# A change to a kernel

A Trainium2 kernel in raw Bass. Each change is traced through the code before it is run; then its result is given, and at the end why.

## The inputs

From the reference program:

~~~python
kernel_name = 'mk_prb_d4_jaxref_r8_4963f0'
~~~

The reference program's inputs, by name, type and shape:

~~~text
L0_attn_hidden_states: float32 [2, 2048, 128]
L0_attn_in_proj_w: float32 [128, 512]
L0_attn_conv_w: float32 [256, 4]
L0_attn_conv_b: float32 [256]
L0_attn_x_proj_w: float32 [256, 96]
L0_attn_dt_proj_w: float32 [64, 256]
L0_attn_dt_proj_b: float32 [256]
L0_attn_dt_ln_w: float32 [64]
L0_attn_b_ln_w: float32 [16]
L0_attn_c_ln_w: float32 [16]
L0_attn_A_log: float32 [256, 16]
L0_attn_D_skip: float32 [256]
L0_attn_out_proj_w: float32 [256, 128]
L0_attn_input_ln_w: float32 [128]
L0_attn_pre_moe_ln_w: float32 [128]
L0_attn_gate_w: float32 [128, 512]
L0_attn_up_w: float32 [128, 512]
L0_attn_down_w: float32 [512, 128]
L0_ffn_gate_w: float32 [32, 128]
L0_ffn_expert_gate: float32 [32, 64, 128]
L0_ffn_expert_up: float32 [32, 64, 128]
L0_ffn_expert_down: float32 [32, 128, 64]
L0_ffn_shared_gate_w: float32 [64, 128]
L0_ffn_shared_up_w: float32 [64, 128]
L0_ffn_shared_down_w: float32 [128, 64]
L1_attn_attention_mask: int32 [4, 512]
L1_attn_Wk: float32 [128, 128]
L1_attn_bk: float32 [128]
L1_attn_Wka: float32 [128, 128]
L1_attn_bka: float32 [128]
L1_attn_Wv: float32 [128, 128]
L1_attn_bv: float32 [128]
L1_attn_gamma: float32 [128]
L1_attn_beta: float32 [128]
L1_ffn_router_w: float32 [128, 4]
L1_ffn_router_b: float32 [4]
L1_ffn_load_balancer: float32 [4]
L1_ffn_sw_w1: float32 [128, 512]
L1_ffn_sw_w3: float32 [128, 512]
L1_ffn_sw_w2: float32 [512, 128]
L1_ffn_me_eq_w: float32 [128, 128]
L1_ffn_me_eq_b: float32 [128]
L1_ffn_me_wv: float32 [128, 128]
L1_ffn_me_bv: float32 [128]
L1_ffn_me_wo: float32 [128, 128]
L1_ffn_me_bo: float32 [128]
L1_ffn_me_c1w: float32 [128, 256]
L1_ffn_me_c1b: float32 [256]
L1_ffn_me_c2w: float32 [256, 128]
L1_ffn_me_c2b: float32 [128]
L1_ffn_ce_syn_w: float32 [128, 128]
L1_ffn_ce_syn_b: float32 [128]
L1_ffn_ce_wv: float32 [128, 128]
L1_ffn_ce_bv: float32 [128]
L1_ffn_ce_wo: float32 [128, 128]
L1_ffn_ce_bo: float32 [128]
L1_ffn_ce_n1g: float32 [128]
L1_ffn_ce_n1b: float32 [128]
L1_ffn_ce_f1w: float32 [128, 256]
L1_ffn_ce_f1b: float32 [256]
L1_ffn_ce_f2w: float32 [256, 128]
L1_ffn_ce_f2b: float32 [128]
L1_ffn_ce_n2g: float32 [128]
L1_ffn_ce_n2b: float32 [128]
L1_ffn_ce_gen_w: float32 [128, 128]
L1_ffn_ce_gen_b: float32 [128]
L1_ffn_ml_w1: float32 [128, 512]
L1_ffn_ml_b1: float32 [512]
L1_ffn_ml_w2: float32 [512, 128]
L1_ffn_ml_b2: float32 [128]
L2_attn_qkv_w: float32 [384, 128]
L2_attn_proj_w: float32 [128, 128]
L2_attn_proj_b: float32 [128]
L2_attn_curvature: float32 [1, 4, 1, 1]
L2_ffn_weight: float32 [128, 128]
L3_attn_Wq: float32 [128, 128]
L3_attn_bq: float32 [128]
L3_attn_Wk: float32 [128, 128]
L3_attn_bk: float32 [128]
L3_attn_Wv: float32 [128, 128]
L3_attn_bv: float32 [128]
L3_attn_Wo: float32 [128, 128]
L3_attn_bo: float32 [128]
L3_ffn_Wq: float32 [128, 512]
L3_ffn_Wkv: float32 [128, 1024]
L3_ffn_Ws: float32 [128, 8]
L3_ffn_Wo: float32 [8, 64, 128]
L3_ffn_bo: float32 [8, 128]
~~~

## The kernel

This version passes the check below. Parts that the changes do not touch are left out, as marked.

~~~python
from contextlib import ExitStack, contextmanager
import numpy as np
import concourse.bass as bass
from concourse import mybir
F32 = mybir.dt.float32
BF16 = mybir.dt.bfloat16
ALU = mybir.AluOpType
ACT = mybir.ActivationFunctionType
AX = mybir.AxisListType
B, S, D = 2, 2048, 128
T = B * S
CH = 512
NC = T // CH
CPB = S // CH
NT = T // 128
# ... lines 16 to 19 left out
        self.at, n = {}, 0
        for name, rows, cols in items:
# ... lines 22 to 25 left out
        o, rows, cols = self.at[name]
# ... lines 27 to 29 left out
        for name, (o, rows, cols) in self.at.items():
            out[0:rows, o:o + cols] = np.asarray(parts[name]).reshape(rows, cols)
        return out
PACKS = {
# ... lines 34 to 70 left out
    def sb(self, name, shape, dt=F32):
        return self.stack.enter_context(self.nc.sbuf_tensor(f"{self.name}_{name}", shape, dt))
    def ps(self, name, shape, dt=F32):
        return self.stack.enter_context(self.nc.psum_tensor(f"{self.name}_{name}", shape, dt))
    def sem(self, name):
        self.sems.append(self.nc.alloc_semaphore(f"{self.name}_{name}"))
        return self.sems[-1]
def wait(eng, sem, value, alone=None):
    eng.wait_ge(sem, value)
    if alone is not None:
        eng.sem_inc(alone, 1)
class Steps:
    def __init__(self, eng, sem):
        self.eng, self.sem, self.base, self.k = eng, sem, 0, 0
# ... lines 85 to 98 left out
        loaded = sc.sem("loaded")
        with nc.Block() as block:
            @block.sync
            def _(sp):
                for dst, src in pairs:
                    sp.dma_start(dst, src).then_inc(loaded, 16)
                sp.wait_ge(loaded, 16 * len(pairs))
# ... lines 106 to 111 left out
        ps = sc.ps("ps", [128, NC * CH])
# ... lines 113 to 115 left out
        act_waits, dve_waits = sc.sem("act_waits"), sc.sem("dve_waits")
# ... lines 117 to 119 left out
            def _(pe):
                if center:
                    with pe.Fori(0, NC) as c:
                        pe.matmul(cols(ps[0:mean_w.shape[1], :], c), mean_w, cols(src, c), start=True, stop=True).then_inc(mean_ready, 1)
                with pe.Fori(0, NC) as c:
                    wait(pe, squared, c + 1)
                    pe.matmul(cols(ps[0:mean_w.shape[1], :], c), mean_w, cols(sq, c), start=True, stop=True).then_inc(var_ready, 1)
# ... lines 127 to 157 left out
        ps = sc.ps("ps", [128, NC * CH])
        ready, act_done, dve_done = sc.sem("ready"), sc.sem("act_done"), sc.sem("dve_done")
        counts = {"act": 0, "dve": 0}
        before = []
# ... lines 162 to 219 left out
        w_ps, o_ps = sc.ps("w_ps", [128, 2, CH]), sc.ps("o_ps", [128, CH])
# ... lines 221 to 247 left out
            def _(act):
                with act.Fori(0, NC) as c:
                    for j, blk in enumerate(blocks):
                        wait(act, gate_ready, c * nb + (j + 1))
                        if j >= 2:
                            wait(act, hid_done, c * nb + (j - 1))
                        act.activation(g_sb[0:m[j], j % 2, :], g_ps[0:m[j], j % 2, :], blk["func"],
                                       bias=blk.get("bias", 0.0)).then_inc(act_done, 1)
# ... lines 256 to 298 left out
            def _(act):
                for n in range(2 * B):
                    wait(act, conv_done, n + 1)
                    y = xs[:, n // B, (n % B) * S:(n % B + 1) * S]
                    act.activation(y, y, ACT.Silu).then_inc(silu_done, 1)
# ... lines 304 to 334 left out
            def _(dve):
                for h in range(2):
                    for b in range(B):
                        wait(dve, ln_done, h * B + b + 1)
                        p, t = pre[:, h, b * S:(b + 1) * S], tmp[:, b * S:(b + 1) * S]
                        dve.scalar_tensor_tensor(out=p, in0=p, scalar=0.0, in1=t, op0=ALU.max, op1=ALU.add).then_inc(dve_done, 1)
# ... lines 341 to 354 left out
        alone, pool_waits = sc.sem("dve_waits"), sc.sem("pool_waits")
# ... lines 356 to 403 left out
            def _(pool):
                with pool.Fori(0, B * NSEG) as g:
                    with pool.Fori(0, D_STATE) as n:
                        wait(pool, c_copied, g * D_STATE + n + 2, pool_waits)
                        for k in range(2):
                            wait(pool, scanned, u(g, n, k) + 3, pool_waits)
                            wait(pool, hc_used, u(g, n, k) + 1, pool_waits)
                            pool.tensor_tensor(hC[:, k, :], h[:, k, :], c_sb[:, :], ALU.mult).then_inc(hc_ready, 1)
# ... lines 412 to 461 left out
    Scope.ended = []
# ... lines 463 to 468 left out
        ident_b = keep("ident_b", [128, 128], BF16)
        C = {k: PACKS["c"].view(ct, k) for k in PACKS["c"].at}
# ... lines 471 to 506 left out
def router_logits(pe, ps, src, w, n, biases=None, ones=None):
# ... lines 508 to 510 left out
        mm = pe.matmul(out, src[:, t * 128:(t + 1) * 128], w, start=True, stop=last)
# ... lines 512 to 528 left out
        ps = sc.ps("ps", [128, T], BF16)
# ... lines 530 to 545 left out
            def _(pe):
                pe.wait_ge(parts_done, 1)
                for q in range(NT // per):
                    for t in range(q * per, (q + 1) * per):
                        mm = pe.transpose(ps[0:3 * e, t * 128:(t + 1) * 128], parts[:, t, :], ident_b)
                    mm.then_inc(turned, 1)
def route_groups(nc, src, router, tri, w):
    groups, kept, k = 8, 4, 8
    with Scope(nc, "route0") as sc:
        score, work = sc.sb("score", [128, NT, NE0]), sc.sb("work", [128, NT, NE0])
# ... lines 556 to 558 left out
        ps = sc.ps("ps", [128, NT * NE0])
        own, logits_ready, scored = sc.sem("dve_step"), sc.sem("logits_ready"), sc.sem("scored")
# ... lines 561 to 563 left out
            def _(pe):
                router_logits(pe, ps, src, router, NE0).then_inc(logits_ready, 1)
            @block.scalar
            def _(act):
                act.wait_ge(logits_ready, 1)
                act.activation(score[:, :, :].rearrange("p t e -> p (t e)"), ps[:, :], ACT.Sigmoid).then_inc(scored, 1)
# ... lines 570 to 594 left out
        W = {k: p.view(wt, k) for k in p.at}
# ... lines 596 to 623 left out
def route_softmax(nc, src, router, biases, ones_row, tri, w):
    with Scope(nc, "route1") as sc:
# ... lines 626 to 628 left out
        ps = sc.ps("ps", [128, NT * NE1])
        own, logits_ready, shifted, exped = sc.sem("dve_step"), sc.sem("logits_ready"), sc.sem("shifted"), sc.sem("exped")
        with nc.Block() as block:
            @block.tensor
            def _(pe):
                router_logits(pe, ps, src, router, NE1, biases, ones_row).then_inc(logits_ready, 1)
            @block.scalar
            def _(act):
                act.wait_ge(shifted, 1)
                act.activation(ex[:, :, :], rank[:, :, :], ACT.Exp).then_inc(exped, 1)
# ... lines 639 to 652 left out
def weighted_sum(nc, name, x, consts, product, wT):
    n = len(consts) + 1
    with Scope(nc, name) as sc:
        w_ps, o_ps = sc.ps("w_ps", [128, n, CH]), sc.ps("o_ps", [128, CH])
        o_sb = sc.sb("o_sb", [128, CH])
# ... lines 658 to 662 left out
            def _(pe):
                with pe.Fori(0, NC) as c:
                    wait(pe, done, c + 1)
                    for k, s in enumerate([s for s, _ in consts] + [sel]):
                        mm = pe.matmul(w_ps[:, k, :], s, cols(wT, c), start=True, stop=True)
                    mm.then_inc(spread, 1)
                    pe.matmul(o_ps[:, :], lhsT, cols(src, c), start=True, stop=True).then_inc(out_ready, 1)
            @block.scalar
            def _(act):
                with act.Fori(0, NC) as c:
                    wait(act, out_ready, c + 1)
                    act.activation(o_sb[:, :], o_ps[:, :], ACT.Identity, bias=bias).then_inc(out_copied, 1)
# ... lines 675 to 686 left out
def linear_attention(nc, x, xn, C, W):
    with Scope(nc, "l1a") as sc:
        h, keys, values, e = (sc.sb(n, [128, T]) for n in ("h", "keys", "values", "e"))
# ... lines 690 to 698 left out
        ps = sc.ps("ps", [128, 8, CH])
# ... lines 700 to 744 left out
HEADS, HD = 16, 8
N_DOT, N_HYP = 6, 4
ST = S // 128
# ... lines 748 to 751 left out
        ps = sc.ps("ps", [128, NT * n])
# ... lines 753 to 755 left out
            def _(pe):
                for t in range(NT):
                    mm = pe.matmul(ps[:, t * n:(t + 1) * n], src[:, t * 128:(t + 1) * 128], w, start=True, stop=True)
                    if t % per == per - 1:
                        mm.then_inc(made, 1)
            @block.scalar
            def _(act):
                for q in range(NT // per):
                    act.wait_ge(made, q + 1)
                    act.activation(dst[:, q * per:(q + 1) * per, :],
                                   ps[:, q * CH:(q + 1) * CH].rearrange("p (t n) -> p t n", n=n), ACT.Copy).then_inc(copied, 1)
def head_inputs(nc, xn, W, cos, sin, jobs):
# ... lines 768 to 771 left out
    with Scope(nc, "hi") as sc:
# ... lines 773 to 786 left out
        with nc.Block() as block:
# ... lines 788 to 803 left out
            def _(act):
                def square(n):
                    act.wait_ge(rotated, n + 1)
                    if n >= 2:
                        act.wait_ge(summed, n - 1)
                    act.activation(sq[:, n % 2, :], a[:, n % 4, :], ACT.Square).then_inc(squared, 1)
                def time_of(n):
                    act.wait_ge(summed, n + 1)
# ... lines 812 to 886 left out
def store_rows(nc, name, m, n, dram, ident_b, negate):
    with Scope(nc, name) as sc:
        parts, rest = sc.sb("parts", [128, 3, n], BF16), sc.sb("rest", [128, n])
        turned_sb = sc.sb("turned", [128, 3, 2, 128], BF16)
        ps = sc.ps("ps", [128, 3, 2, 128], BF16)
        own, split, turned, copied, stored = (sc.sem(k) for k in ("dve_step", "split", "turned_", "copied", "stored"))
        pieces = [(o, min(128, n - o)) for o in range(0, n, 128)]
        with nc.Block() as block:
# ... lines 895 to 907 left out
            def _(pe):
                pe.wait_ge(split, 1)
                for q in range(3):
                    for k, (o, w) in enumerate(pieces):
                        mm = pe.transpose(ps[0:w, q, k, :], parts[:, q, o:o + w], ident_b)
                    mm.then_inc(turned, 1)
            @block.sync
            def _(sp):
                sp.wait_ge(copied, len(pieces))
                for q in range(3):
                    for k, (o, w) in enumerate(pieces):
                        sp.dma_start(dram[q, o:o + w, :], turned_sb[0:w, q, k, :]).then_inc(stored, 16)
                sp.wait_ge(stored, 48 * len(pieces))
Q_STACK, K_STACK = (0, 0, 0, 1, 1, 2), (0, 1, 2, 0, 1, 0)
NP = len(Q_STACK)
def load_stacks(sp, q_dst, k_dst, qd, kd, head, b, sem, rows=HD, at=0):
    tok = bass.ds(b * S, S)
    for dst, src in ((q_dst, qd), (k_dst, kd)):
# ... lines 926 to 979 stand in the diff
    SP_RING, P_RING = 3, 4
    with Scope(nc, name) as sc:
        q, k = sc.sb("q", [64 + rows, 2, S], BF16), sc.sb("k", [64 + rows, 2, S], BF16)
        vq = sc.sb("vq", [128, ST, 4, 32])
        P = sc.sb("P", [128, P_RING, 2, CH])
        o_sb = sc.sb("o_sb", [128, S])
        s_ps, o_ps = sc.ps("s_ps", [128, SP_RING, 2, CH]), sc.ps("o_ps", [128, CH])
        loaded, v_ready = sc.sem("loaded"), sc.sem("v_ready")
        scored, exped, summed = sc.sem("scored"), sc.sem("exped"), sc.sem("summed")
        o_copied, o_stored, pool_step = sc.sem("o_copied"), sc.sem("o_stored"), sc.sem("pool_step")
        alone, sp_waits = sc.sem("pool_waits"), sc.sem("sp_waits")
        n_dma = [0]
        ch = chain(sc, P, s_ps) if chain else None
        with nc.Block() as block:
            @block.sync
            def _(sp):
                with sp.Fori(0, pairs) as hp:
                    sp.wait_ge(summed, (hp + 1) * nh)
                    n_dma[0] = 0
                    for j in range(4):
                        at = slice(64 * (j % 2), 64 * (j % 2) + rows)
                        n_dma[0] += loads(sp, q[at, j // 2, :], k[at, j // 2, :], hp * 2 + j % 2, j // 2, loaded)
                    if ch:
                        n_dma[0] += ch["load"](sp, hp, loaded)
                    wait(sp, o_copied, hp * CPB + (CPB + 1), sp_waits)
                    for j in range(4):
                        head = hp * 2 + (j % 2 + head0)
                        tok = slice((j // 2) * S, (j // 2 + 1) * S)
                        sp.dma_start(o_dram[bass.ds(head * HD, HD), tok], o_sb[32 * j:32 * j + HD, :]).then_inc(o_stored, 16)
                        sp.dma_start(z_dram[bass.ds(head * HD, HD), tok], o_sb[32 * j + HD:32 * j + 2 * HD, :]).then_inc(o_stored, 16)
                    wait(sp, o_stored, (hp + 1) * 128, sp_waits)
            @block.gpsimd
            def _(pool):
                pool.memset(vq[:, :, :, :], 1.0).then_inc(pool_step, 1)
                pool.wait_ge(pool_step, 1)
                with pool.Fori(0, pairs) as hp:
                    wait(pool, summed, (hp + 1) * nh, alone)
                    for b in range(B):
                        src = values[:, b * ST:(b + 1) * ST, bass.ds(hp * 2 * HD + head0 * HD, 2 * HD)]
                        pool.tensor_copy(vq[:, :, 2 * b:2 * b + 2, 0:HD], src.rearrange("p t (v d) -> p t v d", v=2)).then_inc(v_ready, 1)
            @block.tensor
            def _(pe):
                pe.sem_inc(summed, nh)
                def score(hp, n):
                    qc, st, lo = STEPS[n // 2]
                    slot = n % SP_RING
                    pe.wait_ge(ch["freed"] if ch else exped, hp * nh + (n + 1 if n >= SP_RING else SP_RING))
                    diagonal = st >= 4 * qc
# ... lines 1028 to 1034 left out
                    mm.then_inc(scored, 1)
                def weigh(hp, n):
                    qc, st, lo = STEPS[n // 2]
                    pe.wait_ge(exped, hp * nh + (n + 1 + SP_RING))
                    if st == 0:
                        pe.wait_ge(o_copied, hp * CPB + (qc + 1))
# ... lines 1041 to 1044 left out
                    mm.then_inc(summed, 1)
                with pe.Fori(0, pairs) as hp:
                    pe.wait_ge(loaded, (hp + 1) * (16 * n_dma[0]))
                    pe.wait_ge(v_ready, hp * 2 + 2)
                    if ch:
                        ch["pe"](pe, hp, s_ps)
                    score(hp, 0)
                    score(hp, 1)
                    for n in range(0, nh, 2):
                        if n + 2 < nh:
                            score(hp, n + 2)
                            score(hp, n + 3)
                        weigh(hp, n)
                        weigh(hp, n + 1)
            @block.scalar
            def _(act):
                if ch:
                    ch["act"](act, pairs, nh, scored, exped, summed)
                    return
                act.sem_inc(exped, SP_RING)
                with act.Fori(0, pairs) as hp:
                    for n in range(nh):
                        lo = STEPS[n // 2][2]
                        act.wait_ge(scored, hp * nh + (n + 1))
                        act.wait_ge(summed, hp * nh + (n + 1 - P_RING + nh))
                        act.activation(P[:, n % P_RING, :, lo:CH], s_ps[:, n % SP_RING, :, lo:CH], ACT.Exp).then_inc(exped, 1)
            @block.vector
            def _(dve):
                dve.sem_inc(o_copied, 1)
                with dve.Fori(0, pairs) as hp:
                    def collect(qc):
                        dve.wait_ge(summed, hp * nh + (sum(2 * (4 * c + 4) for c in range(qc + 1)) + nh))
                        if qc == 0:
                            dve.wait_ge(loaded, (hp + 1) * (16 * n_dma[0]))
                        dve.tensor_copy(o_sb[:, qc * CH:(qc + 1) * CH], o_ps[:, :]).then_inc(o_copied, 1)
                    if ch:
                        ch["dve"](dve, hp, nh, scored, exped, collect)
# ... lines 1082 to 1087 stand in the diff
        kd = nc.dram_tensor("k_stack", (HEADS, NP, HD, T), BF16).ap()
        qtd = nc.dram_tensor("q_time", (N_HYP, NP, 1, T), BF16).ap()
        ktd = nc.dram_tensor("k_time", (N_HYP, NP, 1, T), BF16).ap()
        m_dot = nc.dram_tensor("m_dot", (3, B * N_DOT * ST, 128), BF16).ap()
        m_hyp = nc.dram_tensor("m_hyp", (3, B * N_HYP * ST, 128), BF16).ap()
        o_dram = nc.dram_tensor("o_sums", (128, T), F32).ap()
        z_dram = nc.dram_tensor("o_weights", (128, T), F32).ap()
        small(nc, "curv", [
            ("dve", lambda e: e.reciprocal(W["inv_c"], W["c"])),
            ("dve", lambda e: e.scalar_tensor_tensor(out=W["q_base"], in0=W["c"], scalar=W["hyp"], in1=W["q_base"],
                                                     op0=ALU.mult, op1=ALU.subtract)),
            ("dve", lambda e: e.tensor_scalar(W["q_base"], W["q_base"], -1.0, None, ALU.mult))])
        with Scope(nc, "l2p") as rot:
            cos, sin = rot.sb("cos", [128, S]), rot.sb("sin", [128, S])
            load(nc, "load_rot", [(cos[:, :], io["rot_cos"]), (sin[:, :], io["rot_sin"])])
            head_inputs(nc, xn, W, cos, sin, [
                dict(w=W["W" + n], ws=W["W" + n + "s"], base=W[n + "_base"], cosine=W[n + "_cos"], times_c=(n == "q"),
                     stack=stack, dram=dram, t_dram=tdram)
                for n, dram, tdram, stack in (("q", qd, qtd, Q_STACK), ("k", kd, ktd, K_STACK))])
        values = sc.sb("values", [128, NT, 128])
        token_major(nc, "proj_v", xn, W["Wv"], 128, values)
# ... lines 1109 to 1127 stand in the diff
            small(nc, "divide", [("dve", lambda e: e.reciprocal(z[:, :], z[:, :])),
# ... lines 1129 to 1144 stand in the diff
            ("act", lambda e: e.activation(t[:, :], m[:, :], ACT.Square)),
            ("act", lambda e: e.activation(t[:, :], t[:, :], ACT.Ln, bias=C["minus_one"])),
            ("act", lambda e: e.activation(t[:, :], t[:, :], ACT.Exp, scale=0.5)),
            ("dve", lambda e: e.tensor_tensor(m[:, :], m[:, :], t[:, :], ALU.add)),
            ("act", lambda e: e.activation(m[:, :], m[:, :], ACT.Ln))] + [
            ("dve", lambda e, h=h: e.tensor_scalar(per_head[:, h, :, :], per_head[:, h, :, :], W["hyp_root"][:, h:h + 1], 1e-6,
                                                   ALU.mult, ALU.add)) for h in range(N_HYP)] + [
            ("act", lambda e: e.activation(m[:, :], m[:, :], ACT.Ln)),
            ("act", lambda e: e.activation(m[:, :], m[:, :], ACT.Exp, scale=-1.0))])
        store_rows(nc, "hyp_rows", m[:, :], B * N_HYP * ST, m_hyp, ident_b, False)
        m_rows = m_hyp.rearrange("q (b h i) t -> q b h (i t)", b=B, h=N_HYP)
        def chain(sc2, P, s_ps):
            mr = sc2.sb("mr", [3, 4, S], BF16)
            mb = sc2.sb("mb", [128, CPB, 4, CH])
            a, u = sc2.sb("a", [128, 4, 2, CH]), sc2.sb("u", [128, 4, 2, CH])
            roots = sc2.sb("roots", [128, 2])
            freed, spread, m_done = sc2.sem("freed"), sc2.sem("spread"), sc2.sem("m_done")
            clipped, rooted, added, logged, shifted = (sc2.sem(n) for n in ("clipped", "rooted", "added", "logged", "shifted"))
            cosh_done, scaled = sc2.sem("arccosh"), sc2.sem("scaled")
            own_a, exp_raw = sc2.sem("act_step"), sc2.sem("exp_raw")
            RING = 3
            def load_m(sp, hp, sem):
                for j in range(4):
                    sp.dma_start(mr[:, j, :], m_rows[:, j // 2, bass.ds(hp * 2 + j % 2, 1), :].rearrange("q h t -> q (h t)")).then_inc(sem, 16)
                return 4
            def pe_part(pe, hp, s_ps):
                for qc in range(CPB):
                    for half in range(2):
                        n = qc * 2 + half
                        if n == 0:
                            pe.wait_ge(freed, hp * (2 * len(STEPS)) + RING)
                        if n >= RING:
                            pe.wait_ge(m_done, hp * 8 + (n - RING + 1))
                        for v in range(2):
                            mm = pe.matmul(s_ps[:, n % RING, v, :], C["ones_b"], mr[:, 2 * half + v, qc * CH:(qc + 1) * CH],
# ... lines 1180 to 1182 left out
            def dve_part(dve, hp, nh, scored, exped, collect):
                for n in range(8):
                    dve.wait_ge(spread, hp * 8 + (n + 1))
                    dve.tensor_copy(mb[:, n // 2, 2 * (n % 2):2 * (n % 2) + 2, :], s_ps[:, n % RING, :, :]).then_inc(m_done, 1)
                dve.wait_ge(m_done, hp * 8 + 8)
                def clip(n):
                    lo = STEPS[n // 2][2]
                    dve.wait_ge(scored, hp * nh + (n + 1))
                    dve.wait_ge(exp_raw, hp * nh + (n + 1))
                    dve.tensor_scalar(a[:, n % 4, :, lo:], s_ps[:, n % RING, :, lo:], least, None, ALU.max).then_inc(freed, 1)
                    dve.wait_ge(freed, hp * nh + (n + 1 + RING))
                    dve.tensor_tensor(u[:, n % 4, :, lo:], a[:, n % 4, :, lo:], a[:, n % 4, :, lo:], ALU.mult).then_inc(clipped, 1)
                def plus(n):
                    lo = STEPS[n // 2][2]
                    dve.wait_ge(rooted, hp * nh + (n + 1))
                    dve.tensor_tensor(u[:, n % 4, :, lo:], a[:, n % 4, :, lo:], u[:, n % 4, :, lo:], ALU.add).then_inc(added, 1)
                def scale(n):
                    lo = STEPS[n // 2][2]
                    dve.wait_ge(cosh_done, hp * nh + (n + 1))
# ... lines 1202 to 1205 left out
                def shift(n):
                    qc, _, lo = STEPS[n // 2]
                    half = n % 2
                    dve.wait_ge(logged, hp * nh + (n + 1))
                    dve.tensor_tensor(u[:, n % 4, :, lo:], u[:, n % 4, :, lo:], mb[:, qc, 2 * half:2 * half + 2, lo:],
                                      ALU.subtract).then_inc(shifted, 1)
                def hide(n):
                    qc, st, lo = STEPS[n // 2]
                    dve.wait_ge(exp_raw, hp * nh + (n + 5))
                    if st >= 4 * qc:
                        keep = masks["seen"].unsqueeze(1).to_broadcast([128, 2, 128])
                        dve.tensor_tensor(P[:, n % 4, :, lo:lo + 128], P[:, n % 4, :, lo:lo + 128], keep, ALU.mult).then_inc(exped, 1)
                    else:
                        dve.sem_inc(exped, 1)
# ... lines 1220 to 1235 left out
            def act_part(act, pairs, nh, scored, exped, summed):
                act.sem_inc(exped, RING)
                act.sem_inc(freed, RING)
                act.sem_inc(exp_raw, 4)
                act.preload_act_table_set("natural_log_exp_and_others")
                def root(hp, n):
                    lo = STEPS[n // 2][2]
                    at = u[:, n % 4, :, lo:]
                    act.wait_ge(clipped, hp * nh + (n + 1))
                    steps(act.activation(at, at, ACT.Ln, bias=C["minus_one"]))
                    act.activation(at, at, ACT.Exp, scale=0.5).then_inc(rooted, 1)
                def cosh(hp, n):
                    lo = STEPS[n // 2][2]
                    at = u[:, n % 4, :, lo:]
                    act.wait_ge(added, hp * nh + (n + 1))
                    act.activation(at, at, ACT.Ln).then_inc(cosh_done, 1)
                def score(hp, n):
                    lo = STEPS[n // 2][2]
                    at = u[:, n % 4, :, lo:]
                    act.wait_ge(scaled, hp * nh + (n + 1))
                    steps(act.activation(at, at, ACT.Ln))
                    act.activation(at, at, ACT.Exp, scale=-1.0).then_inc(logged, 1)
                def exps(hp, n):
                    lo = STEPS[n // 2][2]
                    act.wait_ge(shifted, hp * nh + (n + 1))
                    act.wait_ge(summed, hp * nh + (n + 1 - 4 + nh))
# ... lines 1262 to 1276 left out
def column_softmax_sums(nc, qd, kd, r_dram):
    NHD, G, RING, E_RING, LAG = B * 16, 8, 3, 12, 10
    HALF = S // 2
    rows = NP * HD
    FIRST, LOOP = 2, 6
    N_LOOP = (NHD - FIRST) // LOOP
    with Scope(nc, "cs") as sc:
# ... lines 1284 to 1289 left out
        s_ps, r_ps = sc.ps("s_ps", [128, RING, HALF]), sc.ps("r_ps", [128, 2, CH])
        loaded, r_stored = [sc.sem("loaded0"), sc.sem("loaded1")], [sc.sem("r_stored0"), sc.sem("r_stored1")]
        scored, maxed, exped = sc.sem("scored"), sc.sem("maxed"), sc.sem("exped")
        gap_ready, gap_exped, w_ready = sc.sem("gap_ready"), sc.sem("gap_exped"), sc.sem("w_ready")
        summed, r_copied, own, cleared = sc.sem("summed"), sc.sem("r_copied"), sc.sem("dve_step"), sc.sem("cleared")
        sp_waits, alone = sc.sem("sp_waits"), sc.sem("dve_waits")
        n_dma = 4 * NP
# ... lines 1297 to 1311 left out
        with nc.Block() as block:
            @block.sync
            def _(sp):
                def get(it, p):
                    head = it * 2 + p
# ... lines 1317 to 1339 left out
            def _(pe):
                def score(seg, t, h):
# ... lines 1342 to 1345 left out
                    for c in range(2):
                        half = slice(64 * c, 64 * c + 64)
# ... lines 1348 to 1389 left out
            def _(dve):
# ... lines 1391 to 1414 left out
                def collect(seg, e):
                    p = e % 2
                    dve.wait_ge(summed, seg.count(ST, (e + 1) * ST))
                    dve.wait_ge(r_stored[p], seg.count(8, (e // 2 + 1) * 16))
                    dve.tensor_copy(r_sb[:, p, :], r_ps[:, p, :]).then_inc(r_copied, 1)
# ... lines 1420 to 1447 left out
def embed_attention(nc, x, xn, C, W, io):
    with Scope(nc, "l3a") as sc:
        qd = nc.dram_tensor("q3_parts", (3, HD, NT, 16, 128), BF16).ap()
        kd = nc.dram_tensor("k3_parts", (3, HD, NT, 16, 128), BF16).ap()
# ... lines 1452 to 1467 left out
def route_top3(nc, src, router, tri, s):
    with Scope(nc, "route3") as sc:
        sel, rank = sc.sb("sel", [128, NT, NH3]), sc.sb("rank", [128, NT, NH3])
        gt, eq = (sc.sb(n, [128, NT, NH3, NH3]) for n in ("gt", "eq"))
        ps = sc.ps("ps", [128, NT * NH3])
        own, logits_ready, scored = sc.sem("dve_step"), sc.sem("logits_ready"), sc.sem("scored")
        with nc.Block() as block:
            @block.tensor
            def _(pe):
                router_logits(pe, ps, src, router, NH3).then_inc(logits_ready, 1)
            @block.scalar
            def _(act):
                act.wait_ge(logits_ready, 1)
                act.activation(s.rearrange("p t e -> p (t e)"), ps[:, :], ACT.Sigmoid).then_inc(scored, 1)
            @block.vector
            def _(dve):
                steps = Steps(dve, own)
                dve.wait_ge(scored, 1)
                top_mask(dve, steps, s, sel[:, :, :], TOP3, NH3, tri, gt[:, :, :, :], eq[:, :, :, :], rank[:, :, :])
                steps(dve.tensor_tensor(s, s, sel[:, :, :], ALU.mult))
def start_output(nc, x, s, bo, ident, acc):
    with Scope(nc, "start") as sc:
        sT = sc.sb("sT", [NH3, 2, 4, 128])
        s_ps, a_ps = sc.ps("s_ps", [128, 2, CH]), sc.ps("a_ps", [128, 2, 4, 128])
# ... lines 1492 to 1510 left out
            def _(dve):
                for q in range(NT // 4):
                    dve.wait_ge(turned, q + 1)
                    if q >= 2:
                        dve.wait_ge(added, q - 1)
                    dve.tensor_copy(sT[:, q % 2, :, :].rearrange("p t n -> p (t n)"), s_ps[0:NH3, q % 2, :]).then_inc(turned_sb, 1)
                    dve.wait_ge(added, q + 1)
                    dve.tensor_copy(acc[:, 4 * q:4 * q + 4, :], a_ps[:, q % 2, :, :]).then_inc(copied, 1)
def dense_attention(nc, qd, kd, vd, s, wo2, ident, acc):
    QUADS, UNITS, AHEAD, NEXT, RING = 2 * CPB, 8, 12, 2, 8
# ... lines 1521 to 1524 left out
        P = sc.sb("P", [128, RING, 2, CH])
# ... lines 1526 to 1530 left out
        o_sb = sc.sb("o_sb", [128, 2, CH])
        m_ps, s_ps = sc.ps("m_ps", [128, 2, CH]), sc.ps("s_ps", [128, 2, 2, CH])
        o_ps, x_ps = sc.ps("o_ps", [128, CH]), sc.ps("x_ps", [128, CH])
        loaded, cleared = [sc.sem("loaded0"), sc.sem("loaded1")], sc.sem("cleared")
        max_scored, max_reduced = sc.sem("max_scored"), sc.sem("max_reduced")
        neg_ready, spread, lifted = sc.sem("neg_ready"), sc.sem("spread"), sc.sem("lifted")
        scored, shifted, exped, weighed, pooled = sc.sem("scored"), sc.sem("shifted"), sc.sem("exped"), sc.sem("weighed"), sc.sem("pooled")
        zs_ready, z_ready, z_read = sc.sem("zs_ready"), sc.sem("z_ready"), sc.sem("z_read")
        o_copied, y_ready, y_added = sc.sem("o_copied"), sc.sem("y_ready"), sc.sem("y_added")
        own, alone, sp_waits, pool_waits = sc.sem("dve_step"), sc.sem("dve_waits"), sc.sem("sp_waits"), sc.sem("pool_waits")
        N_DMA = 5
        def half(c):
            return slice(64 * c, 64 * c + 64)
# ... lines 1544 to 1553 left out
                def get(it, p):
                    at = bass.ds(it * DH3, DH3)
                    for c in range(2):
                        for dst, src in ((q, qd), (k, kd)):
                            sp.dma_start(dst[half(c), p, :], src[at, p * S:(p + 1) * S]).then_inc(loaded[p], 16)
                    sp.dma_start(v[:, p, :, :].rearrange("p t d -> p (t d)"),
                                 vd[bass.ds(it, 1), :, p * ST * DH3:(p + 1) * ST * DH3].rearrange("h p n -> (h p) n")).then_inc(loaded[p], 16)
# ... lines 1561 to 1771 left out
        ps = sc.ps("ps", [128, 4, CH])
# ... lines 1773 to 1777 left out
            def _(pe):
                for n, (j, c) in enumerate(steps):
                    if n >= 4:
                        pe.wait_ge(rested, n - 3)
                    pe.matmul(ps[:, n % 4, :], jobs[j][0], cols(xn, c), start=True, stop=True).then_inc(made, 1)
# ... lines 1783 to 1832 left out
        ps = sc.ps("ps", [128, 4, CH])
# ... lines 1834 to 1836 left out
            def _(pe):
                for t in range(NT):
                    if t >= 4:
                        pe.wait_ge(copied, t - 3)
                    pe.matmul(ps[:, t % 4, :], xn[:, t * 128:(t + 1) * 128], w, start=True, stop=True).then_inc(made, 1)
# ... lines 1842 to 1851 left out
            def _(sp):
                for g in range(NT // G):
                    sp.wait_ge(copied, G * (g + 1))
                    for h in range(NH3):
                        sp.dma_start(vd[h, :, g * G:(g + 1) * G, :], V[:, g % 2, h, :, :]).then_inc(stored[g % 2], 16)
                for p in range(2):
                    sp.wait_ge(stored[p], 16 * NH3 * (NT // G // 2))
# ... lines 1859 to 1862 left out
        ps = sc.ps("ps", [128, 4, CH])
# ... lines 1864 to 1867 left out
            def _(pe):
                for n, (j, c) in enumerate(steps):
                    if n >= 4:
                        pe.wait_ge(copied[n % 2], n // 2 - 1)
                    pe.matmul(ps[:, n % 4, :], jobs[j][0], cols(xn, c), start=True, stop=True).then_inc(made, 1)
# ... lines 1873 to 1880 left out
            def _(act):
                copies(act, 0, lambda dst, src, scale: act.activation(dst, src, ACT.Copy, scale=scale))
            @block.vector
            def _(dve):
                copies(dve, 1, lambda dst, src, scale: dve.tensor_scalar(dst, src, scale, None, ALU.mult))
            @block.sync
            def _(sp):
                for j, (_, _, dram) in enumerate(jobs):
                    for which in range(2):
                        sp.wait_ge(copied[which], NC // 2 * (j + 1))
                    sp.dma_start(dram, out[:, j % 2, :]).then_inc(stored[j % 2], 16)
                for p in range(2):
                    sp.wait_ge(stored[p], 16 * (len(jobs) // 2))
def routed_attention(nc, x, xn, C, W, acc):
    with Scope(nc, "l3f") as sc:
        qd = nc.dram_tensor("qf", (NH3 * DH3, T), F32).ap()
        kd = nc.dram_tensor("kf", (NH3 * DH3, T), F32).ap()
# ... lines 1898 to 1905 left out
def store(nc, pairs, name="store"):
# ... lines 1907 to 1910 left out
            def _(sp):
                for dst, src in pairs:
                    sp.dma_start(dst, src).then_inc(stored, 16)
                sp.wait_ge(stored, 16 * len(pairs))
# ... lines 1915 to 1919 left out
            def _(dve):
                dve.tensor_tensor(dst[:, :], dst[:, :], other, ALU.add).then_inc(added, 1)
# ... lines 1922 to 1930 left out
        W = {k: pm.view(wt, k) for k in pm.at}
# ... lines 1932 to 1972 left out
    def blocks(w, rows=128):
# ... lines 1974 to 2008 left out
    head = np.arange(128) // HD
    dot, hyp = head < N_DOT, (head >= N_DOT) & (head < N_DOT + N_HYP)
# ... lines 2011 to 2037 left out
    cos, sin = np.cos(angle).astype(np.float32), np.sin(angle).astype(np.float32)
# ... lines 2039 to 2049 left out
    for row, block, columns in ones:
# ... lines 2051 to 2056 left out
    arrays, io = {}, {}
    for name, a in layouts({k: np.asarray(v) for k, v in inputs.items()}).items():
        arrays[f"in_{name}"] = np.ascontiguousarray(a)
        io[name] = nc.dram_tensor(f"in_{name}", a.shape, mybir.dt.from_np(a.dtype), kind="ExternalInput").ap()
# ... lines 2061 to 2064 left out
~~~

## The check

Each version is built for the chip and then run in the instruction-level simulator with its race detector on. The run must end, and the outputs must be finite and agree with the reference within bounds. A version can fail by a data race, a semaphore race, a deadlock, NaN or inf, wrong values, a read of memory that it has not written, or a refusal by the build. The simulator fills memory that was never written with NaN and refuses most reads of bytes that still belong to an earlier tile.

## Change 1, to the kernel above

~~~diff
--- before.py
+++ after.py
@@ -926,54 +926,6 @@
         stack = src[bass.ds(head, 1), :, :, tok].rearrange("h s d t -> (h s d) t")
         sp.dma_start(dst[at:at + NP * rows, :], stack).then_inc(sem, 16)
     return 2
-def row_extremes(nc, name, loads, rows, heads, m, op, mask, ident_b):
-    with Scope(nc, name) as sc:
-        q, k = sc.sb("q", [64 + rows, 2, S], BF16), sc.sb("k", [64 + rows, 2, S], BF16)
-        mt = sc.sb("mt", [128, 2, ST])
-        ps = sc.ps("ps", [128, 2, S])
-        loaded = [sc.sem("loaded0"), sc.sem("loaded1")]
-        scored, reduced, kept, alone = sc.sem("scored"), sc.sem("reduced"), sc.sem("kept"), sc.sem("dve_waits")
-        n_dma = [0]
-        pairs = heads // 2
-        with nc.Block() as block:
-            @block.sync
-            def _(sp):
-                with sp.Fori(0, B) as b:
-                    with sp.Fori(0, pairs) as hp:
-                        for p in range(2):
-                            sp.wait_ge(scored, ((b * pairs + hp) * 2 + (p + 1 - 2)) * ST + 2 * ST)
-                            n_dma[0] = sum(loads(sp, q[o:o + rows, p, :], k[o:o + rows, p, :], hp * 2 + p, b, loaded[p])
-                                           for o in (0, 64))
-            @block.tensor
-            def _(pe):
-                pe.sem_inc(scored, 2 * ST)
-                with pe.Fori(0, B * pairs) as hp:
-                    for p in range(2):
-                        pe.wait_ge(loaded[p], (hp + 1) * (16 * n_dma[0]))
-                        for i in range(ST):
-                            pe.wait_ge(reduced, (hp * 2 + p) * ST + (i + 1))
-                            n = (i + 1) * 128
-                            for o in range(0, n, CH):
-                                w = min(CH, n - o)
-                                diagonal = o + w == n
-                                half = slice(64 * (o // CH % 2), 64 * (o // CH % 2) + rows)
-                                mm = pe.matmul(ps[:, i % 2, o:o + w], q[half, p, i * 128:(i + 1) * 128], k[half, p, o:o + w],
-                                               start=True, stop=not diagonal)
-                                if diagonal:
-                                    mm = pe.matmul(ps[:, i % 2, n - 128:n], ident_b, mask, start=False, stop=True)
-                            mm.then_inc(scored, 1)
-            @block.vector
-            def _(dve):
-                dve.sem_inc(reduced, 2)
-                with dve.Fori(0, B * pairs) as hp:
-                    for p in range(2):
-                        for i in range(ST):
-                            dve.wait_ge(scored, (hp * 2 + p) * ST + (i + 1 + 2 * ST))
-                            n = (i + 1) * 128
-                            dve.tensor_reduce(mt[:, p, i:i + 1], ps[:, i % 2, 0:n], AX.X, op).then_inc(reduced, 1)
-                        wait(dve, reduced, (hp * 2 + p) * ST + (ST + 2), alone)
-                        dve.tensor_copy(m[:, bass.ds((hp * 2 + p) * ST, ST)], mt[:, p, :]).then_inc(kept, 1)
-                        wait(dve, kept, hp * 2 + (p + 1), alone)
 STEPS = [(qc, st, 128 * max(st - 4 * qc, 0)) for qc in range(CPB) for st in range(4 * qc + 4)]
 def causal_pass(nc, name, loads, rows, pairs, head0, values, o_dram, z_dram, mask_b, ident_b, chain=None):
     nh = 2 * len(STEPS)
@@ -1082,6 +1034,160 @@
                     else:
                         for qc in range(CPB):
                             collect(qc)
+def paired_pass(nc, name, loads, rows, pairs, head0, values, o_dram, z_dram, mask_b, ident_b, ext):
+    nh = 2 * len(STEPS)
+    SP_RING, P_RING, M_RING, PER_N = 2, 4, 3, 2
+    chunks = [(i, o, min(CH, (i + 1) * 128 - o)) for i in range(ST) for o in range(0, (i + 1) * 128, CH)]
+    items = [x for hp in range(pairs) for x in ext["items"][hp]]
+    n_units = [len(ext["items"][hp]) * len(chunks) for hp in range(pairs)]
+    first_unit = [sum(n_units[:hp]) for hp in range(pairs)]
+    first_item = [sum(len(ext["items"][h]) for h in range(hp)) for hp in range(pairs)]
+    with Scope(nc, name) as sc:
+        q, k = sc.sb("q", [128, 2, 2, S], BF16), sc.sb("k", [128, 2, 2, S], BF16)
+        qm, km = sc.sb("qm", [128, 2, S], BF16), sc.sb("km", [128, 2, S], BF16)
+        vq = sc.sb("vq", [128, 2, ST, 4, 32])
+        P = sc.sb("P", [128, P_RING, 2, CH])
+        o_sb = sc.sb("o_sb", [128, 2, S])
+        mu = sc.sb("mu", [128, 2, ST, CPB])
+        s_ps, m_ps, o_ps = sc.ps("s_ps", [128, SP_RING, 2, CH]), sc.ps("m_ps", [128, M_RING, CH]), sc.ps("o_ps", [128, CH])
+        loaded, m_loaded = [sc.sem("loaded0"), sc.sem("loaded1")], [sc.sem("m_loaded0"), sc.sem("m_loaded1")]
+        v_ready, filled, cleared = sc.sem("v_ready"), sc.sem("filled"), sc.sem("cleared")
+        scored, exped, summed = sc.sem("scored"), sc.sem("exped"), sc.sem("summed")
+        m_scored, reduced, kept = sc.sem("m_scored"), sc.sem("reduced"), sc.sem("kept")
+        o_copied, o_stored = sc.sem("o_copied"), [sc.sem("o_stored0"), sc.sem("o_stored1")]
+        n_dma, m_dma = [0], [0]
+        def half(c, n=64):
+            return slice(64 * c, 64 * c + n)
+        with nc.Block() as block:
+            @block.sync
+            def _(sp):
+                def get(hp):
+                    n_dma[0] = sum(loads(sp, q[half(v, rows), hp % 2, b, :], k[half(v, rows), hp % 2, b, :], hp * 2 + v, b, loaded[hp % 2])
+                                   for b in range(B) for v in range(2))
+                def get_item(x):
+                    b, h = items[x]
+                    m_dma[0] = sum(ext["loads"](sp, qm[half(c, ext["rows"]), x % 2, :], km[half(c, ext["rows"]), x % 2, :], h, b,
+                                                m_loaded[x % 2]) for c in range(2))
+                sp.wait_ge(cleared, 4)
+                get(0)
+                get_item(0)
+                get_item(1)
+                get(1)
+                for hp in range(pairs):
+                    for x in range(first_item[hp], first_item[hp] + len(ext["items"][hp])):
+                        if x + 2 < len(items):
+                            sp.wait_ge(m_scored, (x + 1) * len(chunks))
+                            get_item(x + 2)
+                    if hp + 2 < pairs:
+                        sp.wait_ge(summed, (hp + 1) * nh)
+                        get(hp + 2)
+                    sp.wait_ge(o_copied, (hp + 1) * CPB)
+                    for j in range(4):
+                        head = hp * 2 + j % 2 + head0
+                        tok = slice((j // 2) * S, (j // 2 + 1) * S)
+                        sp.dma_start(o_dram[head * HD:(head + 1) * HD, tok], o_sb[32 * j:32 * j + HD, hp % 2, :]).then_inc(o_stored[hp % 2], 16)
+                        sp.dma_start(z_dram[head * HD:(head + 1) * HD, tok], o_sb[32 * j + HD:32 * j + 2 * HD, hp % 2, :]).then_inc(o_stored[hp % 2], 16)
+                for p in range(2):
+                    sp.wait_ge(o_stored[p], (pairs + 1 - p) // 2 * 128)
+            @block.gpsimd
+            def _(pool):
+                pool.memset(vq[:, :, :, :, :], 1.0).then_inc(filled, 1)
+                pool.wait_ge(filled, 1)
+                for hp in range(pairs):
+                    if hp >= 2:
+                        pool.wait_ge(summed, (hp - 1) * nh)
+                    at = hp * 2 * HD + head0 * HD
+                    for b in range(B):
+                        pool.tensor_copy(vq[:, hp % 2, :, 2 * b:2 * b + 2, 0:HD], values[:, b * ST:(b + 1) * ST, at:at + 2 * HD].rearrange(
+                            "p t (v d) -> p t v d", v=2)).then_inc(v_ready, 1)
+            @block.tensor
+            def _(pe):
+                def score(hp, n):
+                    qc, st, lo = STEPS[n // 2]
+                    at = hp * nh + n
+                    if at >= SP_RING:
+                        pe.wait_ge(exped, at - SP_RING + 1)
+                    diagonal = st >= 4 * qc
+                    for v in range(2):
+                        mm = pe.matmul(s_ps[:, n % SP_RING, v, lo:CH], k[half(v), hp % 2, n % 2, st * 128:(st + 1) * 128],
+                                       q[half(v), hp % 2, n % 2, qc * CH + lo:(qc + 1) * CH], start=True, stop=not diagonal)
+                    if diagonal:
+                        for v in range(2):
+                            mm = pe.matmul(s_ps[:, n % SP_RING, v, lo:lo + 128], ident_b, mask_b, start=False, stop=True)
+                    mm.then_inc(scored, 1)
+                def weigh(hp, n):
+                    qc, st, lo = STEPS[n // 2]
+                    pe.wait_ge(exped, hp * nh + n + 1)
+                    if st == 0 and hp * CPB + qc:
+                        pe.wait_ge(o_copied, hp * CPB + qc)
+                    for v in range(2):
+                        j = 2 * (n % 2) + v
+                        mm = pe.matmul(o_ps[32 * j:32 * j + 32, lo:CH], vq[:, hp % 2, st, j, :], P[:, n % P_RING, v, lo:CH],
+                                       start=(st == 0), stop=(st == 4 * qc + 3))
+                    mm.then_inc(summed, 1)
+                def extreme(u):
+                    x, (i, o, w) = u // len(chunks), chunks[u % len(chunks)]
+                    if u % len(chunks) == 0:
+                        pe.wait_ge(m_loaded[x % 2], (x // 2 + 1) * 16 * m_dma[0])
+                    if u >= M_RING:
+                        pe.wait_ge(reduced, u - M_RING + 1)
+                    n = (i + 1) * 128
+                    diagonal = o + w == n
+                    mm = pe.matmul(m_ps[:, u % M_RING, 0:w], qm[half(u % 2), x % 2, i * 128:(i + 1) * 128],
+                                   km[half(u % 2), x % 2, o:o + w], start=True, stop=not diagonal)
+                    if diagonal:
+                        mm = pe.matmul(m_ps[:, u % M_RING, w - 128:w], ident_b, ext["mask"], start=False, stop=True)
+                    mm.then_inc(m_scored, 1)
+                pe.wait_ge(cleared, 4)
+                for hp in range(pairs):
+                    pe.wait_ge(loaded[hp % 2], (hp // 2 + 1) * 16 * n_dma[0])
+                    pe.wait_ge(v_ready, hp * 2 + 2)
+                    score(hp, 0)
+                    score(hp, 1)
+                    for n in range(0, nh, 2):
+                        if n + 2 < nh:
+                            score(hp, n + 2)
+                            score(hp, n + 3)
+                        for u in range(PER_N * n, min(PER_N * (n + 2), n_units[hp])):
+                            extreme(first_unit[hp] + u)
+                        weigh(hp, n)
+                        weigh(hp, n + 1)
+            @block.scalar
+            def _(act):
+                for hp in range(pairs):
+                    for n in range(nh):
+                        lo = STEPS[n // 2][2]
+                        act.wait_ge(scored, hp * nh + n + 1)
+                        if hp * nh + n >= P_RING:
+                            act.wait_ge(summed, hp * nh + n - P_RING + 1)
+                        act.activation(P[:, n % P_RING, :, lo:CH], s_ps[:, n % SP_RING, :, lo:CH], ACT.Exp).then_inc(exped, 1)
+            @block.vector
+            def _(dve):
+                for tile in (q[:, :, :, :], k[:, :, :, :], qm[:, :, :], km[:, :, :]):
+                    dve.memset(tile, 0.0).then_inc(cleared, 1)
+                dve.memset(mu[:, :, :, :], ext["none"]).then_inc(kept, 1)
+                dve.wait_ge(kept, 1)
+                def extreme(u):
+                    x, (i, o, w) = u // len(chunks), chunks[u % len(chunks)]
+                    dve.wait_ge(m_scored, u + 1)
+                    dve.tensor_reduce(mu[:, x % 2, i, o // CH:o // CH + 1], m_ps[:, u % M_RING, 0:w], AX.X, ext["op"]).then_inc(reduced, 1)
+                    if u % len(chunks) == len(chunks) - 1:
+                        b, h = items[x]
+                        at = (b * ext["heads"] + h) * ST
+                        dve.wait_ge(reduced, u + 1)
+                        dve.tensor_reduce(ext["m"][:, at:at + ST], mu[:, x % 2, :, :], AX.X, ext["op"]).then_inc(kept, 1)
+                        dve.wait_ge(kept, x + 2)
+                def collect(hp, qc):
+                    dve.wait_ge(summed, hp * nh + sum(2 * (4 * c + 4) for c in range(qc + 1)))
+                    if qc == 0 and hp >= 2:
+                        dve.wait_ge(o_stored[hp % 2], hp // 2 * 128)
+                    dve.tensor_copy(o_sb[:, hp % 2, qc * CH:(qc + 1) * CH], o_ps[:, :]).then_inc(o_copied, 1)
+                for hp in range(pairs):
+                    for n in range(0, nh, 2):
+                        for u in range(PER_N * n, min(PER_N * (n + 2), n_units[hp])):
+                            extreme(first_unit[hp] + u)
+                        if n + 2 == nh or STEPS[n // 2 + 1][0] > STEPS[n // 2][0]:
+                            collect(hp, STEPS[n // 2][0])
 def causal_attention(nc, x, xn, C, W, io, ident_b, masks):
     with Scope(nc, "l2") as sc:
         qd = nc.dram_tensor("q_stack", (HEADS, NP, HD, T), BF16).ap()
@@ -1109,19 +1215,27 @@
         m = sc.sb("m", [128, B * N_DOT * ST])
         def dot_loads(sp, q, k, head, b, sem):
             return load_stacks(sp, q, k, qd, kd, head, b, sem)
-        row_extremes(nc, "dot_max", dot_loads, 48, N_DOT, m, ALU.max, masks["neg_qk"], ident_b)
-        store_rows(nc, "dot_m", m[:, :], B * N_DOT * ST, m_dot, ident_b, True)
+        def cos_loads(sp, q, k, head, b, sem):
+            return load_stacks(sp, q, k, qd, kd, head + (N_DOT + N_HYP), b, sem)
+        def pairs_of(hp):
+            return [(b, hp * 2 + v) for v in range(2) for b in range(B)]
+        paired_pass(nc, "cos", cos_loads, 48, (HEADS - N_DOT - N_HYP) // 2, N_DOT + N_HYP, values, o_dram, z_dram, masks["neg_kq"], ident_b,
+                    dict(items=[pairs_of(hp) for hp in range(N_DOT // 2)], loads=dot_loads, rows=48, heads=N_DOT, m=m, op=ALU.max,
+                         mask=masks["neg_qk"], none=-3e38))
+        store_rows(nc, "dot_rows", m[:, :], B * N_DOT * ST, m_dot, ident_b, True)
         m_rows = m_dot.rearrange("q (b h i) t -> q b h (i t)", b=B, h=N_DOT)
         def dot_b_loads(sp, q, k, head, b, sem):
             sp.dma_start(q[48:51, :], m_rows[:, b, bass.ds(head, 1), :].rearrange("q h t -> q (h t)")).then_inc(sem, 16)
             sp.dma_start(k[48:51, :], io["ones_b"][0:3, 0:S]).then_inc(sem, 16)
             return load_stacks(sp, q, k, qd, kd, head, b, sem) + 2
-        causal_pass(nc, "dot", dot_b_loads, 51, N_DOT // 2, 0, values, o_dram, z_dram, masks["neg_kq"], ident_b)
-        def cos_loads(sp, q, k, head, b, sem):
-            return load_stacks(sp, q, k, qd, kd, head + (N_DOT + N_HYP), b, sem)
-        causal_pass(nc, "cos", cos_loads, 48, (HEADS - N_DOT - N_HYP) // 2, N_DOT + N_HYP, values, o_dram, z_dram,
-                    masks["neg_kq"], ident_b)
-        hyperbolic(nc, C, W, qd, kd, qtd, ktd, m_hyp, values, o_dram, z_dram, io, ident_b, masks)
+        def hyp_loads(sp, q, k, head, b, sem):
+            return (load_stacks(sp, q, k, qd, kd, head + N_DOT, b, sem) +
+                    load_stacks(sp, q, k, qtd, ktd, head, b, sem, rows=1, at=48))
+        m_least = sc.sb("m_least", [128, B * N_HYP * ST])
+        paired_pass(nc, "dot", dot_b_loads, 51, N_DOT // 2, 0, values, o_dram, z_dram, masks["neg_kq"], ident_b,
+                    dict(items=[pairs_of(0), pairs_of(1), []], loads=hyp_loads, rows=54, heads=N_HYP, m=m_least, op=ALU.min,
+                         mask=masks["big_qk"], none=3e38))
+        hyperbolic(nc, C, W, hyp_loads, m_least, m_hyp, values, o_dram, z_dram, io, ident_b, masks)
         with Scope(nc, "l2o") as so:
             y, z = so.sb("y", [128, T]), so.sb("z", [128, T])
             load(nc, "load_y", [(y[:, :], o_dram), (z[:, :], z_dram)])
@@ -1129,16 +1243,11 @@
                                  ("dve", lambda e: e.tensor_tensor(y[:, :], y[:, :], z[:, :], ALU.mult)),
                                  ("act", lambda e: e.activation(W["bin"], W["bin"], ACT.Sign))])
             linear(nc, "proj_o", [dict(terms=[(W["Wo"], y), (W["bin"], xn)], dst=x, by="dve", bias=W["proj_b"], add=x)])
-def hyperbolic(nc, C, W, qd, kd, qtd, ktd, m_hyp, values, o_dram, z_dram, io, ident_b, masks):
+def hyperbolic(nc, C, W, loads, m, m_hyp, values, o_dram, z_dram, io, ident_b, masks):
     least = float(np.float32(1.0 + 1e-7))
     rows = 54
-    def loads(sp, q, k, head, b, sem):
-        return (load_stacks(sp, q, k, qd, kd, head + N_DOT, b, sem) +
-                load_stacks(sp, q, k, qtd, ktd, head, b, sem, rows=1, at=48))
     with Scope(nc, "hyp") as sc:
-        m = sc.sb("m", [128, B * N_HYP * ST])
         t = sc.sb("t", [128, B * N_HYP * ST])
-        row_extremes(nc, "hyp_min", loads, rows, N_HYP, m, ALU.min, masks["big_qk"], ident_b)
         per_head = m[:, :].rearrange("p (b h i) -> p h b i", b=B, h=N_HYP)
         small(nc, "hyp_m", [
             ("dve", lambda e: e.tensor_scalar(m[:, :], m[:, :], least, None, ALU.max)),
~~~

### Trace

1. Inventory of the diff.
- `row_extremes` removed: buffers q, k, mt, an 8-bank `ps`, and its semaphores.
- `paired_pass` added: q, k, qm, km, vq, P, o_sb, mu; PSUM s_ps, m_ps, o_ps; 16 semaphores; static Python loops on all five engines.
- `causal_attention`: "cos" now runs first and fills `m`. `store_rows` is renamed "dot_rows". "dot" then runs and fills the new `m_least`. `hyp_loads` moves here.
- `hyperbolic`: takes `loads` and `m`; its own `m`, `loads` and minimum pass go.

2. Constants. CPB = 4, ST = 16. `STEPS` has 4+8+12+16 = 40 entries, so nh = 80. `chunks` has 4·(1+2+3+4) = 40 entries. Four items per hp give 160 units, and PER_N·nh = 160, so the slices `range(PER_N * n, min(PER_N * (n + 2), n_units[hp]))` cover 0..159 exactly. For "dot" at hp = 2, n_units is 0 and every range is empty. "cos" has 12 items, "dot" 8.

3. Space. PSUM: s_ps 2·2 = 4 banks, m_ps 3, o_ps 1, total 8 of 8. SBUF per partition: q+k 32 KiB, qm+km 16, vq 16, P 16, o_sb 16, mu 0.5, so 96.5 KiB. The hyperbolic `causal_pass`, with the same `values` live, takes q+k 16, vq 8, P 16, o_sb 8, mr 16, mb 32, a+u 32 = 128 KiB. `m_least` (512 bytes) replaces the `m` formerly in "hyp". It fits.

4. Names. Would scope "dot" with tensor `m_ps` collide with the former scope "dot_m" with `ps`? The rename to "dot_rows" removes that. `l2_m` and `l2_m_least` differ.

5. Who writes the 64-row operands? Matmuls read `q[half(v), ...]`, 64 rows, while loads fill 48, 51 or 54. DVE memsets all four tiles, with `.then_inc(cleared, 1)` each. SP and PE both wait `cleared` >= 4, so rows 48..63 are zero and add nothing to a K=64 product. The loads land after the memset.

6. Load semaphores. "cos": get(0) makes 8 DMAs on loaded0, so PE waits 128; get(1) uses loaded1; get(2) is issued after `summed` >= 80, and PE waits loaded0 >= 256. `summed` at 80 means weigh(0,79) is complete. MATMULs complete in program order by the Trainium skill's TensorE page, so every read of slot 0 is over. Item x+2 loads after `m_scored` >= (x+1)·40, when item x has been fully read. PE had already waited the full count on `m_loaded[x % 2]`, so two batches never share one count in flight. Item DMAs: 4 for "cos" (64), 8 for "dot" (128). Main "dot": 4 per call, 16 DMAs, 256.

7. s_ps ring. score(n+2) waits `exped` >= n+1, so exp n has left slot n%2. At the boundary, hp=1, n=0: at=80, exped >= 79, exp 78 done, same slot. ACT writes P slot n%4 after `summed` >= n-3, so weigh n-4 is complete; 80 is a multiple of 4, so slots continue over hp. weigh n waits exped >= n+1. The two row tiles v=0 and v=1 write different banks, and the K=128 mask matmul adds to `lo:lo+128` after the start. Closed.

8. m_ps ring. Unit u waits `reduced` >= u-2, so unit u-3 is out; DVE reads after `m_scored` >= u+1. Units 3 and 0 use different row tiles in one bank, but that wait separates them. Last unit of "cos", u=479: reduced >= 477, unit 476 in slot 2, as 479%3 = 2. Only unit reductions increment `reduced`, so the item reductions do not disturb the count.

9. o_ps. `start=(st == 0)` comes with lo = 0 and clears bits only in the bank and quadrant 32j. Four j values keep separate quadrants. The cumulative counts for collect are 8, 24, 48, 80. PE at qc=1 waits o_copied >= 1; at hp=1, qc=0 it waits >= 4. A DVE read against a PE write of that bank is thus ordered both ways.

10. Could PE and DVE lock? PE order per n: scores, four extremes, weigh n, n+1. DVE order: four extremes, then collect at a qc end. Collect at n=6 waits summed 8, which PE reaches after its extremes of n=6, all of which DVE has served. At n=8 PE extremes need reductions that follow collect(0), and collect(0) needs only completed weighs. At hp=2 collect waits `o_stored[0]` >= 128: SP stored hp=0 after summed 80 and o_copied 4. SP in hp=1 waits m_scored up to 320, produced in hp=1. Items 4 and 5 were fetched by x=2,3 during hp=0. No cycle. The final store waits are 256 and 128, matching two batches and one batch of 8 DMAs.

11. DVE same-engine reads. The VectorE page warns that the DRAIN does not make a read after write safe. The mu memset is followed by `dve.wait_ge(kept, 1)`; the item reduction waits reduced >= u+1; afterwards kept >= x+2 (memset 1, item 0 makes 2). mu alternates by x%2, and entries no chunk writes hold `none`, neutral for max or min.

12. Index match. The old column was ((b·pairs+hp)·2+p)·ST; the new is (b·heads+h)·ST, the same "(b h i)" order. Items are (b, h). "cos" writes all 192 columns of `m`, "dot" all 128 of `m_least`, before `store_rows` and `hyperbolic` read them. qtd and ktd come from `head_inputs`, earlier.

13. Pool. vq is filled whole, `filled` waited, then values overwrite columns 0:8. The hp=2 copy waits summed >= 80. PE waits v_ready 2, 4, 6. The copy shape is [128,16,2,8] on both sides. The memset of vq has four contiguous free dimensions, which the Trainium skill's 4-D operand layout covers. GpSimd touches no PSUM.

14. ACT and output. o_sb slot hp%2 is rewritten only at hp=2, behind the store wait. o_dram rows (hp·2+v+head0)·8 are disjoint over passes. The hyperbolic tail with its `causal_pass` call is left out; the printed parameters `loads`, `rows`, `m` keep their old meaning.

15. Weighing. No fault found. The riskiest new access is m_ps reuse with all eight banks live, closed by `pe.wait_ge(reduced, u - M_RING + 1)`; next is the item prefetch, closed by the m_scored wait. Residual risk lies in builder limits on the five-dimension memset and in left-out lines. The forecast is a pass.

Verdict before the run: it passes the check (chance of passing: 85 in 100).

### Result

The version passed the check. It also gave the right result on a Trainium2 chip.

## Why change 1 passed

A near version failed with a semaphore race:

~~~text
SemaphoreRace: DVE (I-9971) waits for semaphore $182 cos_o_stored >= 128, which can be met by SP (I-5641) (incremented it to 16), SP (I-5642) (incremented it to 32), SP (I-5643) (incremented it to 48), SP (I-5644) (incremented it to 64), SP (I-5645) (incremented it to 80), SP (I-5646) (incremented it to 96), SP (I-5647) (incremented it to 112), SP (I-5648) (incremented it to 128) and also by SP (I-5670) (incremented it to 144), SP (I-5671) (incremented it to 160), SP (I-5672) (incremented it to 176), SP (I-5673) (incremented it to 192), SP (I-5674) (incremented it to 208), SP (I-5675) (incremented it to 224), SP (I-5676) (incremented it to 240), SP (I-5677) (incremented it to 256): on hardwa [cut]
~~~

From that version to this one:

~~~diff
--- before.py
+++ after.py
@@ -1055,5 +1055,5 @@
         scored, exped, summed = sc.sem("scored"), sc.sem("exped"), sc.sem("summed")
         m_scored, reduced, kept = sc.sem("m_scored"), sc.sem("reduced"), sc.sem("kept")
-        o_copied, o_stored, alone = sc.sem("o_copied"), sc.sem("o_stored"), sc.sem("dve_waits")
+        o_copied, o_stored = sc.sem("o_copied"), [sc.sem("o_stored0"), sc.sem("o_stored1")]
         n_dma, m_dma = [0], [0]
         def half(c, n=64):
@@ -1086,7 +1086,8 @@
                         head = hp * 2 + j % 2 + head0
                         tok = slice((j // 2) * S, (j // 2 + 1) * S)
-                        sp.dma_start(o_dram[head * HD:(head + 1) * HD, tok], o_sb[32 * j:32 * j + HD, hp % 2, :]).then_inc(o_stored, 16)
-                        sp.dma_start(z_dram[head * HD:(head + 1) * HD, tok], o_sb[32 * j + HD:32 * j + 2 * HD, hp % 2, :]).then_inc(o_stored, 16)
-                sp.wait_ge(o_stored, pairs * 128)
+                        sp.dma_start(o_dram[head * HD:(head + 1) * HD, tok], o_sb[32 * j:32 * j + HD, hp % 2, :]).then_inc(o_stored[hp % 2], 16)
+                        sp.dma_start(z_dram[head * HD:(head + 1) * HD, tok], o_sb[32 * j + HD:32 * j + 2 * HD, hp % 2, :]).then_inc(o_stored[hp % 2], 16)
+                for p in range(2):
+                    sp.wait_ge(o_stored[p], (pairs + 1 - p) // 2 * 128)
             @block.gpsimd
             def _(pool):
@@ -1180,5 +1181,5 @@
                     dve.wait_ge(summed, hp * nh + sum(2 * (4 * c + 4) for c in range(qc + 1)))
                     if qc == 0 and hp >= 2:
-                        dve.wait_ge(o_stored, (hp - 1) * 128)
+                        dve.wait_ge(o_stored[hp % 2], hp // 2 * 128)
                     dve.tensor_copy(o_sb[:, hp % 2, qc * CH:(qc + 1) * CH], o_ps[:, :]).then_inc(o_copied, 1)
                 for hp in range(pairs):
~~~

The riskiest place is the reuse of `o_sb` slot 0 at hp = 2, while older stores may be in flight. `dve.wait_ge(o_stored[hp % 2], hp // 2 * 128)` waits for 128 on `o_stored[0]`. Only the eight hp = 0 stores can supply that: hp = 1 increments `o_stored[1]`. The hp = 2 stores follow `sp.wait_ge(o_copied, (hp + 1) * CPB)`, that is 12, which needs the hp = 2 copies behind this very wait.

The near version had one `o_stored`. Its DVE wait was `(hp - 1) * 128`, also 128, but SP issued the hp = 1 stores without waiting for those of hp = 0. The message names both groups: I-5641 to I-5648 counting to 128, and I-5670 to I-5677 counting on to 256. By the message, an hp = 1 increment could therefore stand in for an hp = 0 one in DVE's count of 128.

The rule comes from the message and the DMA page of the Trainium skill: two DMAs in flight on one semaphore can fill each other's count, so slots whose DMAs are in flight together, unordered, need their own where a wait counts only one slot's. The near version on a chip is not run. The other hazards close as well: `s_ps`, `m_ps`, `o_ps`, `P` and the loads each have a wait with the right count.

The trace in hindsight. The forecast was right. Step 10 has the needed wait, `o_stored[0]` >= 128, but tests it only for deadlock, and step 14 only says the slot is "behind the store wait". Neither asks which increments can meet it, the one point the near version failed on; step 6 asked that only of the item loads.

Step 5 is false for part of the change: "rows 48..63 are zero". In "dot" the main operands carry 51 rows and the `m_least` operands 54, so only rows 51..63 and 54..63 stay zero. The conclusion holds.

These recounts agree: 40 chunks, 160 units, 96.5 KiB, 8 banks, final waits 256 and 128. The result settles step 15's doubt about the five-dimension memset. Step 14 left the hyperbolic tail to unprinted lines.

To carry over. When DMA stores are double-buffered, list for each wait that frees a slot every increment that can be in flight then. Give each slot its own semaphore if the next slot's stores are issued without waiting for the earlier ones.
